# A change to a kernel

A Trainium2 kernel in raw Bass. Each change is traced through the code before it is run; then its result is given, and at the end why.

## The inputs

From the reference program:

~~~python
kernel_name = 'mk_metaformer_d4_conv_nchw256_r4_7619d2'
~~~

The reference program's inputs, by name, type and shape:

~~~text
x: float32 [16, 64, 24, 24]
L0_conv_w1: float32 [8, 64]
L0_conv_b1: float32 [8]
L0_conv_w2: float32 [64, 8]
L0_conv_b2: float32 [64]
L0_ffn_gate_w: float32 [64, 8]
L0_ffn_gate_b: float32 [8]
L0_ffn_W1: float32 [8, 64, 128]
L0_ffn_b1: float32 [8, 128]
L0_ffn_W2: float32 [8, 128, 64]
L0_ffn_b2: float32 [8, 64]
L1_conv_w1: float32 [8, 64]
L1_conv_b1: float32 [8]
L1_conv_w2: float32 [2, 128, 8]
L1_conv_b2: float32 [2, 128]
L1_ffn_Wr: float32 [64, 8]
L1_ffn_br: float32 [8]
L1_ffn_ln_g: float32 [8, 64]
L1_ffn_ln_b: float32 [8, 64]
L1_ffn_W1: float32 [8, 64, 256]
L1_ffn_b1: float32 [8, 256]
L1_ffn_W2: float32 [8, 256, 64]
L1_ffn_b2: float32 [8, 64]
L2_conv_w1: float32 [32, 64]
L2_conv_w2: float32 [64, 32]
L2_conv_w_enc: float32 [1, 64]
L2_conv_b_enc: float32 [1]
L2_ffn_router_w: float32 [8, 64]
L2_ffn_w1: float32 [8, 682, 64]
L2_ffn_w2: float32 [8, 64, 682]
L2_ffn_w3: float32 [8, 682, 64]
L3_conv_weight: float32 [64, 1, 3, 3]
L3_conv_bias: float32 [64]
L3_ffn_router_w: float32 [8, 64]
L3_ffn_w1: float32 [8, 682, 64]
L3_ffn_w2: float32 [8, 64, 682]
L3_ffn_w3: float32 [8, 682, 64]
~~~

## The kernel

This version passes the check below. Parts that the changes do not touch are left out, as marked.

~~~python
import numpy as np
import concourse.bass as bass
from concourse import mybir
from contextlib import ExitStack
FP32 = mybir.dt.float32
FP16 = mybir.dt.float16
I32 = mybir.dt.int32
ALU = mybir.AluOpType
ACT = mybir.ActivationFunctionType
AX = mybir.AxisListType
ds = bass.ds
B, C, HW = 16, 64, 24
PIX = HW * HW
P = 128
HALVES = 2
HB = B // HALVES
QS = HB // 2
NTOK = HB * PIX
NT = NTOK // P
QT = NT // 2
E, TOPK = 8, 2
ROWS = 256
SUB = ROWS // P
UNROLL = 4
INNER = 16
TILES = -(-((TOPK * NTOK + E * (ROWS - 1)) // ROWS) // UNROLL) * UNROLL
WORD = 7
MAXE = -(-NTOK // ROWS)
AHEAD = 3
WSCALE = 16.0
RW = 2 * C + 2
H0, H1, H2 = 128, 256, 682
CH = 114
NCH = 6
HP = NCH * CH
SPLIT = 3
NSP = 2 * SPLIT
TBANK = 4
TB = [(b * TBANK, min(QT, (b + 1) * TBANK)) for b in range(-(-QT // TBANK))]
EPS_C, EPS_T = 1e-6, 1e-5
BIG = 1e30
SPARSE = 2
SPAN = 4
NS = NT // SPAN
XB = 8
NXB = -(-NT // XB)
LN1, CONV, LN2, ROUTE, FIRST, WPREP, LAST = 0, 10, 50, 60, 90, 100, 999
CONV_STEPS = [37, 25, 15, 30]
FAR = 33632256.0
_K = {}
_at = 0
for _n, _w in (("ident", P), ("tri", P), ("blk", P), ("i2", C), ("haar", QT * QS * 4), ("ind", QT * QS),
               ("mask", 2), ("e8", E), ("k4", 4), ("dest", TOPK * NT), ("tile", TILES + WORD - UNROLL), ("thr", MAXE)):
    _K[_n] = (_at, _w)
    _at += _w
KCOLS = _at
def constants():
    k = np.zeros((P, KCOLS), np.float32)
    p = np.arange(P)
    def put(name, a):
        k[:, _K[name][0]:_K[name][0] + _K[name][1]] = np.asarray(a, np.float32).reshape(-1, _K[name][1])
# ... lines 62 to 73 left out
    put("mask", np.stack([p < P // 2, p >= P // 2], -1))
    dest = p[:, None] * NT + np.arange(NT)[None]
    put("dest", np.concatenate([dest + k * NTOK for k in range(TOPK)], 1))
    put("e8", (E - np.arange(E))[None])
    put("k4", (4 - np.arange(4))[None])
    put("tile", np.arange(TILES + WORD - UNROLL)[None] - 1)
    put("thr", (np.arange(MAXE) * ROWS)[None])
    return k
_S = {}
# ... lines 83 to 88 left out
SCOLS = _at
def token_major(x):
    a = x.reshape(HALVES, 2, QS, C, PIX).transpose(0, 2, 4, 1, 3).reshape(HALVES, QT, P, 2 * C)
    return np.ascontiguousarray(a.transpose(0, 2, 1, 3).reshape(HALVES, P, NT * C))
def image_major(t):
    a = t.reshape(HALVES, P, QT, 2, C).transpose(0, 2, 1, 3, 4).reshape(HALVES, QS, PIX, 2, C)
    return np.ascontiguousarray(a.transpose(0, 3, 1, 4, 2).reshape(B, C, HW, HW))
def small_table(w):
    t = np.zeros((P, SCOLS), np.float32)
    def put(name, rows, cols, a):
        at = _S[name][0]
        t[rows, at + cols.start:at + cols.stop] = a
# ... lines 101 to 128 left out
def bias_table(w):
    ln = [np.concatenate([w[f"L1_ffn_ln_{n}"].T] * 2, 0) for n in ("g", "b")]
    b1 = [w["L0_ffn_b1"].T, w["L1_ffn_b1"].reshape(2 * E, P).T]
    return np.ascontiguousarray(np.concatenate(b1 + ln, 1))
def out_bias(w):
    return np.ascontiguousarray(np.concatenate([w[f"L{l}_ffn_b2"].reshape(1, E * C) for l in (0, 1)], 1))
def narrow_experts(w, l):
    up = np.concatenate([w[f"L{l}_ffn_W1"].transpose(1, 0, 2).reshape(C, -1)] * 2, 0)
    w2 = w[f"L{l}_ffn_W2"].reshape(E, -1, P, C).transpose(2, 0, 1, 3).reshape(P, -1)
    return np.ascontiguousarray(np.concatenate([up, w2], 1))
def wide_experts(w, l):
    pad = HP - H2
    ups = []
    for n in ("w1", "w3"):
        u = np.pad(w[f"L{l}_ffn_{n}"], ((0, 0), (0, pad), (0, 0))).transpose(2, 0, 1).reshape(C, E * HP)
        ups.append(np.concatenate([u, u], 0))
    d = np.pad(w[f"L{l}_ffn_w2"], ((0, 0), (0, 0), (0, pad))).transpose(2, 0, 1).reshape(NCH, CH, E, C)
    return (np.ascontiguousarray(np.concatenate(ups, 1)),
            np.ascontiguousarray(d.transpose(1, 2, 0, 3).reshape(CH, E * NSP * C)))
class Woven:
    def __init__(self, steps):
        self.steps, self.at = steps, next(steps, None)
    def upto(self, stage):
        while self.at is not None and self.at <= stage:
            self.at = next(self.steps, None)
class Turn:
    def __init__(self):
        self.n = {}
    def __call__(self, sem, by=1):
        self.n[id(sem)] = self.n.get(id(sem), 0) + by
        return self.n[id(sem)]
def program(nc, I, out):
    ctx = ExitStack()
    with ctx:
        def sb(name, shape, dt=FP32):
            return ctx.enter_context(nc.sbuf_tensor(name, shape, dt))
        def sem(name):
            return ctx.enter_context(nc.semaphore(name))
        NL = 4
        rows_d = [[nc.dram_tensor(f"rows_{l}_{h}", [TILES * ROWS, RW // 2], I32).ap() for h in range(HALVES)] for l in range(SPARSE, NL)]
        y_d = [nc.dram_tensor(f"y_{h}", [TOPK * NTOK, C], FP32).ap() for h in range(HALVES)]
        K = sb("K", [P, KCOLS])
        S = sb("S", [P, SCOLS])
        x = [sb(f"x{h}", [P, NT, C]) for h in range(HALVES)]
        xn = sb("xn", [P, NT, C])
        tmp = sb("tmp", [P, NT, C])
        rowsb = [sb(f"rowsb{h}", [P, NT, RW], FP16) for h in range(HALVES)]
        w01 = sb("w01", [P, 2 * E * (H0 + H1)], FP16)
        wA = {0: w01[:, 0:E * H0], 1: w01[:, 2 * E * H0:2 * E * H0 + E * H1]}
        wB = {0: w01[:, E * H0:2 * E * H0], 1: w01[:, 2 * E * H0 + E * H1:]}
        wD = {0: sb("w0d", [P, E * 2 * C], FP16), 1: sb("w1d", [P, E * 4 * C], FP16)}
        bias = sb("bias_sb", [P, 5 * E])
        b1T = {0: bias[:, 0:E], 1: bias[:, E:3 * E]}
        lnT = bias[:, 3 * E:5 * E]
        gA, gB = sb("gA", [P, E * NCH * CH], FP16), sb("gB", [P, E * NCH * CH], FP16)
        uA, uB = sb("uA", [P, E * NCH * CH], FP16), sb("uB", [P, E * NCH * CH], FP16)
        dW = sb("dW", [CH, E * NSP * 2 * C], FP16)
        dV = dW[:, :].rearrange("p (k s c) -> p k s c", s=2, c=C)
        stage = [sb(f"stage{i}", [P, E * (H1 + 2 * C)]) for i in range(2)]
        id16, tri16, one16 = (sb(n, [P, P], FP16) for n in ("id16", "tri16", "one16"))
        onef = sb("onef", [P, 2])
        i15 = sb("i15", [P, C])
# ... lines 191 to 193 left out
        ex = sb("ex", [P, NT * E + NT])
        mt = sb("mt", [P, E * NT], FP16)
        incl = sb("incl", [P, E, NT])
        r8 = sb("r8", [P, 6, E])
        spare = tmp[:, :, :].rearrange("p t c -> p (t c)")
        cmp_ = spare[:, 0:E * MAXE]
        NEID = TILES + WORD - UNROLL
        eidf = spare[0:1, E * MAXE:(MAXE + NEID) * E]
        eidr = spare[0:1, (MAXE + NEID) * E:(MAXE + NEID) * E + NEID]
        eidw = spare[0:1, (MAXE + NEID) * E + NEID:(MAXE + NEID) * E + NEID + TILES // UNROLL]
        eid = [sb(f"eid{h}", [1, TILES // UNROLL], I32) for h in range(HALVES)]
        pos = [sb(f"pos{h}", [P, TOPK, NT], I32) for h in range(HALVES)]
        gts = [sb(f"gts{h}", [P, TOPK, NT]) for h in range(HALVES)]
        mx = tmp[:, 0:8, :].rearrange("p (k t) c -> p k t c", k=2)
        nsW = sb("nsW", [P, QS, C])
        sm = sb("sm", [P, 64])
        mid = sb("mid", [P, QS])
        gate = sb("gate", [P, QS])
        par = sb("par", [P, 4, QS])
        gx = sb("gx", [P, 4 * QS * C])
        srow = gx[0:1, :].rearrange("p (k c) -> p k c", k=2)
        nsA, nsY, nsZ = (gx[:, k * QS * C:(k + 1) * QS * C].rearrange("p (s c) -> p s c", c=C) for k in (1, 2, 3))
        xs = [sb(f"xs{i}", [P, SUB * RW], FP16) for i in range(UNROLL)]
        xT = [sb(f"xT{i}", [P, ROWS], FP16) for i in range(UNROLL)]
        ids = [sb(f"ids{h}", [P, TILES * SUB], I32) for h in range(HALVES)]
        land = sb("land", [P, NT, C])
        flat_land = land[:, :, :].rearrange("p t c -> p (t c)")
        gd = [flat_land[:, h * NT * E:(h + 1) * NT * E].rearrange("p (t e) -> p t e", e=E) for h in range(HALVES)]
        b2 = flat_land[0:1, 2 * NT * E:2 * NT * E + 2 * E * C].bitcast(FP16)
        b2p = flat_land[0:2, 2 * NT * E:2 * NT * E + E * C].bitcast(FP16)
        act = [sb(f"act{i}", [P, 2 * ROWS]) for i in range(2)]
        hb = [sb(f"hb{i}", [P, 2 * ROWS]) for i in range(2)]
        prod = act + hb
        hl = [sb(f"hl{i}", [P, 4 * ROWS], FP16) for i in range(SPLIT)]
        hid = hb
        NARROW_END = E * (H0 + C)
        NARROW = {0: E * (H0 + C), 1: E * (H1 + 2 * C)}
        up_in = {0: stage[0][:, 0:E * H0], 1: stage[1][:, 0:E * H1]}
        w2_in = {0: stage[0][:, E * H0:NARROW[0]], 1: stage[1][:, E * H1:NARROW[1]]}
        hid_hl = [t[:, :] for t in hl[0:2]] + [t[:, :].bitcast(FP16) for t in act]
        ybuf = sb("ysb", [P, UNROLL * SUB * C])
        ysb = [ybuf[:, i * SUB * C:(i + 1) * SUB * C] for i in range(UNROLL)]
        tg = [ybuf[:, i * SPAN * C:(i + 1) * SPAN * C] for i in range(2)]
        b2_in = stage[0][0:1, NARROW_END:NARROW_END + 2 * E * C]
        PW = HW + 2
        pad = w01[:, 0:2 * QS * PW * PW].bitcast(FP32).rearrange("p (s a b) -> p s a b", s=QS, a=PW)
        PB = [ctx.enter_context(nc.psum_tensor(f"bank{i}", [P, 512], FP32)) for i in range(8)]
        def kc(name, rows=P):
            return K[0:rows, _K[name][0]:_K[name][0] + _K[name][1]]
        def sc(name, p0=0, p1=P):
            return S[p0:p1, _S[name][0]:_S[name][0] + _S[name][1]]
        ident = kc("ident")
        PARTS = [(0, 4 * TBANK), (4 * TBANK, NT)]
        NP = len(PARTS)
        names = ("const_ld small_ld rows_zero x_ld0 x_ld1 dve_chain consts_done centred squared "
                 "var_ready std_ready xn_ready mixed_ready sums_ps rows_ready cov_ps diag_ready tr_ps normv_ready "
                 "norm_root ns_ready ns_ps col_ps v_ready hid_ps hid_ready gate_ps gate_ready gain_ps applied "
                 "pool_ps out4_ps out4_ready gate_wide par_ready band_ps band_ready z_ps z_ready t_ps t_done "
                 "split_hi logits_ps logit_shift exp_ready onehot_ready rank_ps pos_ready route_ready second_dest second_sent "
                 "xT_ps xT_done h_ps s_ready hp_ready y_grp y_done combined "
                 "stage_ld0 stage_ld1 stage_used w_hi w_lo gelu_ready prod_ready hi_ready conv_done res_ps stored "
                 "bias_ld b_done l1b_ps w01_done b2_ld b2_moved "
                 "split_lo xt_ps xt_done cnt_ps cnt_read gain_read res_read up_ps gelu_done lo_ready down_ps gated added").split()
        s = {n: sem(n) for n in names}
        xs_ld = [sem(f"xs_ld{i}") for i in range(UNROLL)]
        first_sent = [sem(f"first_sent{p}") for p in range(NP)]
        table_filled = [[sem(f"table_filled_{l}_{h}") for h in range(HALVES)] for l in range(SPARSE, NL)]
        y_in = [[sem(f"y_in_{h}_{p}") for p in range(NP)] for h in range(HALVES)]
        y_st = [sem(f"y_st{i}") for i in range(UNROLL)]
        block = ctx.enter_context(nc.Block())
        PIECES, UPW = 5, E // 2 * HP
        FILL = TILES * ROWS // P * (RW // 2)
        BLANK = NT * C // (RW // 2)
        NFILL = -(-FILL // (BLANK * (RW // 2)))
        G = 3
        NUNIT = NS * E
        def n_of(l, h):
            return l * HALVES + h
        def m_of(l, h):
            return (l - SPARSE) * HALVES + h
        def group_base(l, h):
            return m_of(l, h) * TILES * G
        def unit_base(l, h):
            return n_of(l, h) * NUNIT
        def slot_base(l, h):
            return NUNIT * (h if l == 0 else HALVES + 2 * h)
        def slots(l):
            return [(s8, e, c) for s8 in range(NS) for e in range(E) for c in range(l + 1)]
        def stages(l):
            first = [LN1 + k / 4 for k in range(8)] + [LN1 + k for k in range(2, 10)]
            return ((first if l > SPARSE else [LN1 + k for k in range(10)]) + [CONV + k for k in range(CONV_STEPS[l])] + [LN2 + k for k in range(10)]
                    + [ROUTE + k for k in range(26)])
        def weave(l, h):
            todo = stages((n_of(l, h) + 1) // HALVES)
            if (l, h) == (0, 0):
                todo += [FIRST + k for k in range(8)]
            if (l, h) == (1, 0):
                todo += [WPREP + k for k in range(3 * PIECES)]
            n = len(slots(l))
            used = n * 45 // 100 if (l, h) == (1, 1) else n - 4
            return [todo[min(len(todo), -(-(v + 1) * len(todo) // used)) - 1] for v in range(n)]
        def tile_base(l, h):
            return m_of(l, h) * TILES
        NSLOT = TILES * G
        def inner(l, h):
            if (l, h) == (NL - 1, 1):
                todo, begin, over = [LN1 + k / 4 for k in range(8)], 5 * G, 8 * G
            else:
                l2 = (n_of(l, h) + 1) // HALVES
                todo, begin, over = stages(l2), (G if l2 == SPARSE else 5 * G), INNER * G
            return [-1] * begin + [todo[min(len(todo), -(-(v + 1) * len(todo) // over)) - 1] for v in range(NSLOT - begin)]
        def inner_end(l, h):
            plan = inner(l, h)
            return plan.index(plan[-1]) // G
        LOOPS = TILES // UNROLL
        def experts(eng, h, i, tiles=range(-1, WORD - 1)):
            w = eng.value_load(eid[h][0:1, ds(i, 1)], min_val=0, max_val=E ** WORD - 1)
            return {k: eng.snap((w >> (3 * (k + 1))) & (E - 1), min_val=0, max_val=E - 1) for k in tiles}
        def split_base(l, h):
            return m_of(l, h) * TILES * SPLIT
        def hold(k, g):
            return prod[g]
        def wait_from(eng, semaphore, value):
            if not isinstance(value, int) or value > 0:
                eng.wait_ge(semaphore, value)
        def pieces(s4):
            m = s4 // 2
            mixed = mx[:, s4 % 2, 2 * m:2 * m + 2, :].rearrange("p q c -> p (q c)")
            if s4 % 2 == 0:
                return [pair(xn, 9 * m + k) for k in range(4)] + [mixed]
            return [mixed] + [pair(xn, 9 * m + 5 + k) for k in range(4)]
        def pair(t, j):
            return t[:, 2 * j:2 * j + 2, :].rearrange("p q c -> p (q c)")
        def words(h):
            return rowsb[h][:, :, :].rearrange("p t c -> p (t c)").bitcast(I32)
        def returned(l, h):
            free = xn if (l, h) == (NL - 1, 1) else land
            return [words(h).bitcast(FP32)[:, 0:NT * C].rearrange("p (t c) -> p t c", c=C), free[:, :, :]]
        def dest_column(h):
            return words(h).bitcast(FP32).rearrange("p (t c) -> p t c", c=RW // 2)[:, :, RW // 2 - 1]
        def gain_view(v):
            m, k = divmod(v, 3)
            t0 = 9 * m + (0, 4, 5)[k]
            return t0, t0 + (4, 1, 4)[k]
        BP = PB[7]
        @block.sync
        def _(sp):
            turn = Turn()
            sp.dma_start(x[0][:, :, :].rearrange("p t c -> p (t c)"), I["tokens"][0]).then_inc(s["x_ld0"], 16)
            sp.dma_start(K[:, :], I["konst"]).then_inc(s["const_ld"], 16)
            sp.dma_start(S[:, :], I["small"]).then_inc(s["small_ld"], 16)
            sp.dma_start(x[1][:, :, :].rearrange("p t c -> p (t c)"), I["tokens"][1]).then_inc(s["x_ld1"], 16)
            sp.dma_start(bias[:, :], I["bias"]).then_inc(s["bias_ld"], 16)
            sp.dma_start(b2_in, I["out_bias"]).then_inc(s["b2_ld"], 16)
            for l in (0, 1):
                sp.dma_start(stage[l][:, 0:NARROW[l]], I[f"narrow{l}"]).then_inc(s[f"stage_ld{l}"], 16)
            def load_stage(l, pieces):
                for k in pieces:
                    if l == 2 and k < 2:
                        sp.wait_ge(s["stage_used"], k + 1)
                    else:
                        sp.wait_ge(s["w_lo"], (l - 2) * PIECES + max(k - 1, 0))
                    if k < 4:
                        dst, src = stage[k % 2][:, 0:UPW], I[f"up{l}"][:, k * UPW:(k + 1) * UPW]
                    else:
                        dst, src = stage[k % 2][0:CH, 0:E * NCH * C], I[f"down{l}"]
                    sp.dma_start(dst, src).then_inc(s[f"stage_ld{k % 2}"], 16)
# ... lines 361 to 364 left out
            def moe(l, h):
                n, tb = m_of(l, h), tile_base(l, h)
                ahead = 2
                def load(t, i, k):
                    r = (k + t) % UNROLL
                    wait_from(sp, s["xT_done"], i * UNROLL + (tb + k + t - UNROLL + 1))
                    sp.dma_start(xs[r][:, :].bitcast(I32), rows_d[l - SPARSE][h][ds((i * UNROLL + (k + t)) * ROWS, ROWS), :].rearrange(
                        "(p s) c -> p (s c)", s=SUB)).then_inc(xs_ld[r], 16)
                sp.wait_ge(first_sent[0], 16 * PARTS[0][1] * (n + 1))
                sp.wait_ge(first_sent[1], 16 * (NT - PARTS[0][1]) * (n + 1))
# ... lines 375 to 381 left out
                def body(i, last=False):
                    for k in range(UNROLL):
                        if not (last and k + ahead >= UNROLL):
                            load(UNROLL + ahead, i, k)
# ... lines 386 to 389 left out
            def bring(l, h):
                for k in range(UNROLL):
                    sp.wait_ge(y_st[k], 16 * SUB * LOOPS * (m_of(l, h) + 1))
                if (l, h) != (NL - 1, 1):
                    wait_from(sp, s["combined"], NP * m_of(l, h))
                for p, (t0, t1) in enumerate(PARTS):
                    for k in range(TOPK):
                        src = y_d[h][k * NTOK:(k + 1) * NTOK, :].rearrange("(p t) c -> p t c", p=P)[:, t0:t1, :]
                        sp.dma_start(returned(l, h)[k][:, t0:t1, :], src).then_inc(y_in[h][p], 16)
            for l in range(SPARSE, NL):
                if l == 3:
                    load_stage(3, range(1, PIECES))
                for h in range(HALVES):
                    moe(l, h)
                bring(l, 1)
            for h in range(HALVES):
                for p, (t0, t1) in enumerate(PARTS):
                    sp.wait_ge(s["combined"], NP * m_of(NL - 1, h) + p + 1)
                    sp.dma_start(out[h].rearrange("p (t c) -> p t c", c=C)[:, t0:t1, :], x[h][:, t0:t1, :]
                                 ).then_inc(s["stored"], 16)
            sp.wait_ge(s["stored"], 16 * NP * HALVES)
        @block.gpsimd
        def _(pool):
            blank = land[:, :, :].rearrange("p t c -> p (t c)")[:, 0:BLANK * (RW // 2)]
            pool.memset(blank, 0.0).then_inc(s["rows_zero"], 1)
            pool.memset(onef[:, :], 1.0).then_inc(s["rows_zero"], 1)
            pool.wait_ge(s["rows_zero"], 2)
            pool.memset(blank.rearrange("p (r c) -> p r c", c=RW // 2)[:, :, RW // 2 - 1], FAR).then_inc(s["rows_zero"], 1)
            pool.wait_ge(s["rows_zero"], 3)
            for h in range(HALVES):
                pool.wait_ge(s[f"x_ld{h}"], 16)
            for l in range(SPARSE, NL):
                for h in range(HALVES):
                    flat = rows_d[l - SPARSE][h].rearrange("(p r) c -> p (r c)", p=P)
                    for c0 in range(0, FILL, BLANK * (RW // 2)):
                        w = min(BLANK * (RW // 2), FILL - c0)
                        pool.dma_start(flat[:, c0:c0 + w], blank.bitcast(I32)[:, 0:w]
                                       ).then_inc(table_filled[l - SPARSE][h], 16)
            def scatter(l, h):
                n = m_of(l, h)
                pool.wait_ge(table_filled[l - SPARSE][h], 16 * NFILL)
                pool.wait_ge(s["pos_ready"], n + 1)
                def send(k, j, sent):
                    pool.indirect_dma_start(rows_d[l - SPARSE][h], bass.IndirectOffsetOnAxis(pos[h][:, k, j:j + 1], 0),
                                            words(h)[:, j * RW // 2:(j + 1) * RW // 2], None).then_inc(sent, 16)
                for p, (t0, t1) in enumerate(PARTS):
                    for j in range(t0, t1):
                        send(0, j, first_sent[p])
                        yield
                for p, (t0, t1) in enumerate(PARTS):
                    pool.wait_ge(first_sent[p], 16 * (t1 - t0) * (n + 1))
                    pool.tensor_copy(dest_column(h)[:, t0:t1], kc("dest")[:, NT + t0:NT + t1]).then_inc(s["second_dest"], 1)
                    pool.wait_ge(s["second_dest"], NP * n + p + 1)
                    for j in range(t0, t1):
                        send(1, j, s["second_sent"])
                        yield
            def back(l, h, aside):
                todo, begin = TOPK * NT, inner_end(l, h) - 1
                left = TILES - begin
                for t in range(TILES):
                    k = t - begin
                    for _ in range((k + 1) * todo // left - k * todo // left if k >= 0 else 0):
                        next(aside, None)
                    pool.wait_ge(s["y_done"], tile_base(l, h) + t + 1)
                    for u in range(SUB):
                        pool.indirect_dma_start(y_d[h], bass.IndirectOffsetOnAxis(ids[h][:, t * SUB + u:t * SUB + u + 1], 0),
                                                ysb[t % UNROLL][:, u * C:(u + 1) * C], None, bounds_check=TOPK * NTOK - 1,
                                                oob_is_err=False).then_inc(y_st[t % UNROLL], 16)
                for _ in aside:
                    pass
            def dense(l, h, aside, begin):
                ub = unit_base(l, h)
                for u in range(NUNIT):
                    s8 = u // E
                    xv = x[h][:, s8 * SPAN:(s8 + 1) * SPAN, :].rearrange("p t c -> p (t c)")
                    pool.wait_ge(s["gated"], ub + u + 1)
                    wait_from(pool, s["added"], ub + u)
                    pool.tensor_tensor(xv, xv, tg[u % 2], ALU.add).then_inc(s["added"], 1)
                    if u >= begin:
                        next(aside, None)
                        next(aside, None)
            placed = weave(1, 1).index(next(k for k in weave(1, 1) if k >= ROUTE + 20)) // 2 + 4
            first = scatter(SPARSE, 0)
            for l in range(SPARSE):
                for h in range(HALVES):
                    dense(l, h, first, placed if (l, h) == (1, 1) else NUNIT)
            for l in range(SPARSE, NL):
                for _ in first:
                    pass
                back(l, 0, scatter(l, 1))
                first = scatter(l + 1, 0) if l + 1 < NL else iter(())
                back(l, 1, first)
        @block.scalar
        def _(a):
            turn = Turn()
            def ln(base):
                for p, (t0, t1) in enumerate(PARTS):
                    yield base + 2 + p
                    a.wait_ge(s["centred"], turn(s["centred"]))
                    a.activation(tmp[:, t0:t1, :], xn[:, t0:t1, :], ACT.Square).then_inc(s["squared"], 1)
                yield base + 7
                a.wait_ge(s["var_ready"], turn(s["var_ready"]))
                a.activation(st[:, 3, :], st[:, 2, :], ACT.Sqrt).then_inc(s["std_ready"], 1)
            def relu(hr, b1):
                a.wait_ge(s["hid_ps"], turn(s["hid_ps"]))
                if b1 is None:
                    a.activation(mid[0:hr, :], BP[0:hr, 0:QS], ACT.Relu).then_inc(s["hid_ready"], 1)
                else:
                    a.activation(mid[0:hr, :], BP[0:hr, 0:QS], ACT.Relu, bias=b1[0:hr, :]).then_inc(s["hid_ready"], 1)
            def sigmoid(b2):
                a.wait_ge(s["gate_ps"], turn(s["gate_ps"]))
                if b2 is None:
                    a.activation(gate[:, :], BP[:, 0:QS], ACT.Sigmoid).then_inc(s["gate_ready"], 1)
                else:
                    a.activation(gate[:, :], BP[:, 0:QS], ACT.Sigmoid, bias=b2).then_inc(s["gate_ready"], 1)
            def conv0():
                yield CONV + 8
                a.wait_ge(s["normv_ready"], turn(s["normv_ready"]))
                a.activation(sm[:, 12:16], sm[:, 8:12], ACT.Sqrt).then_inc(s["norm_root"], 1)
                yield CONV + 28
                relu(16, sc("c0b1"))
                yield CONV + 30
                sigmoid(sc("c0b2"))
            def conv1():
                yield CONV + 3
                relu(16, sc("c1b1"))
                yield CONV + 5
                a.wait_ge(s["out4_ps"], turn(s["out4_ps"]))
                for k in range(4):
                    ins = a.activation(par[:, k, :], BP[:, k * QS:(k + 1) * QS], ACT.Sigmoid, bias=sc("c1b2")[:, k:k + 1])
                ins.then_inc(s["out4_ready"], 1)
            def conv2():
                yield CONV + 3
                a.wait_ge(s["z_ps"], turn(s["z_ps"]))
                a.activation(sm[:, 16:32], BP[:, 0:16], ACT.Sigmoid, bias=sc("c2be")).then_inc(s["z_ready"], 1)
                yield CONV + 6
                relu(C, None)
                yield CONV + 8
                sigmoid(None)
            def conv3():
                yield from ()
            def prep(l, h):
# ... lines 532 to 537 left out
                for p, (t0, t1) in enumerate(PARTS):
                    yield ROUTE + p
                    a.wait_ge(s["xn_ready"], 2 * NP * n_of(l, h) + NP + p + 1)
                    a.activation(rowsb[h][:, t0:t1, 0:C], xn[:, t0:t1, :], ACT.Copy).then_inc(s["split_hi"], 1)
                yield ROUTE + 14
                a.wait_ge(s["logit_shift"], n_of(l, h) + 1)
                a.activation(ex[:, :], ex[:, :], ACT.Exp).then_inc(s["exp_ready"], 1)
                if l < SPARSE:
                    for b in range(NXB):
                        t0, t1 = b * XB, min(NT, (b + 1) * XB)
                        yield ROUTE + 16 + 2 * b
                        a.wait_ge(s["xt_ps"], turn(s["xt_ps"]))
                        src = BP[:, :].bitcast(FP16)[:, 0:(t1 - t0) * P].rearrange("p (t c) -> p t c", c=P)
                        a.activation(rowsb[h][:, t0:t1, 0:P], src, ACT.Copy).then_inc(s["xt_done"], 1)
            def wprep(l):
                for k in range(PIECES):
                    yield WPREP + 3 * k
                    a.wait_ge(s[f"stage_ld{k % 2}"], 16 * turn(s[f"stage_ld{k % 2}"]))
                    if k < 4:
                        dst = (gA, uA)[k // 2][:, k % 2 * UPW:(k % 2 + 1) * UPW]
                        src = stage[k % 2][:, 0:UPW]
                    else:
                        dst = dV[:, :, 0, :]
                        src = stage[0][0:CH, 0:E * NSP * C].rearrange("p (k c) -> p k c", c=C)
                    a.activation(dst, src, ACT.Copy, scale=WSCALE).then_inc(s["w_hi"], 1)
            def first_weights(l):
                yield FIRST + 4
                if l == 0:
                    a.wait_ge(s["stage_ld0"], 16 * turn(s["stage_ld0"]))
                    a.wait_ge(s["b2_ld"], 16)
                    for k in range(SPARSE):
                        for h in range(HALVES):
                            a.wait_ge(table_filled[k][h], 16 * NFILL)
                    a.activation(b2[:, 0:2 * E * C], b2_in, ACT.Copy, scale=WSCALE)
                else:
# ... lines 573 to 591 left out
            def moe(l, h, aside):
# ... lines 593 to 595 left out
                def silu(i, k, g):
                    q = k * G + g
                    w = i * (UNROLL * G) + (gb + q)
                    a.wait_ge(s["h_ps"], w + 1)
                    wait_from(a, s["hp_ready"], i * (UNROLL * SPLIT) + (sb_ + (k - 1) * SPLIT + g + 1))
                    a.activation(hold(k, g)[0:CH, :], PB[q % 2][0:CH, :], ACT.Silu, scale=1.0 / WSCALE
                                 ).then_inc(s["s_ready"], 1)
                def high(i, k, g):
                    w = i * (UNROLL * G) + (gb + k * G + g)
                    a.wait_ge(s["prod_ready"], w + 1)
                    wait_from(a, s["y_grp"], w + 1 - G)
                    a.activation(hl[g][0:CH, 0:2 * ROWS], hold(k, g)[0:CH, :], ACT.Copy).then_inc(s["hi_ready"], 1)
                def take(i, k, t):
                    r = (k + t) % UNROLL
                    a.wait_ge(s["xT_ps"], i * UNROLL + (tb + k + t + 1))
                    dest = xs[r][:, :].bitcast(FP32).rearrange("p (s c) -> p s c", s=SUB)[:, :, RW // 2 - 1]
                    a.activation(ids[h][:, ds((i * UNROLL + (k + t)) * SUB, SUB)], dest, ACT.Copy)
                    a.activation(xT[r][:, :], PB[6][:, :].bitcast(FP16)[:, 0:ROWS], ACT.Copy
                                 ).then_inc(s["xT_done"], 1)
                def body(i, first=False, last=False):
                    for k in range(UNROLL):
                        for g in range(G):
                            silu(i, k, g)
                            if g > 0:
                                high(i, k, g - 1)
                            elif k > 0:
                                high(i, k - 1, G - 1)
                            elif not first:
                                high(i - 1, UNROLL - 1, G - 1)
                            if g == 1 and not (last and k + 2 >= UNROLL):
                                take(i, k, 2)
# ... lines 627 to 636 left out
            def after(l, h):
                if (l, h) == (NL - 1, 1):
                    return
                yield from prep(*divmod(n_of(l, h) + 1, HALVES))
                if (l, h) == (0, 0):
                    yield from first_weights(1)
                if (l, h) == (1, 0):
                    yield from wprep(2)
# ... lines 645 to 656 left out
        def _(v):
            turn = Turn()
            def link(ins):
                ins.then_inc(s["dve_chain"], 1)
                v.wait_ge(s["dve_chain"], turn(s["dve_chain"]))
            def bc(ap, m):
                return ap.unsqueeze(2).broadcast_to([ap.shape[0], ap.shape[1], m])
            def bt(ap, m):
                return ap.unsqueeze(1).broadcast_to([ap.shape[0], m, ap.shape[1]])
            def combine(l, h, p):
                t0, t1 = PARTS[p]
# ... lines 668 to 713 left out
            def gained(dst, src, m, op):
                v.wait_ge(s["gain_ps"], turn(s["gain_ps"]))
                for k in range(3 * m, 3 * m + 3):
                    t0, t1 = gain_view(k)
                    g = BP[:, (k % 3) * P:(k % 3 + 1) * P]
                    g = g.unsqueeze(1).broadcast_to([P, t1 - t0, P])
                    d = dst[:, 2 * t0:2 * t1, :].rearrange("p (t q) c -> p t (q c)", q=2)
                    r = src[:, 2 * t0:2 * t1, :].rearrange("p (t q) c -> p t (q c)", q=2)
                    ins = v.tensor_tensor(d, r, g, op)
                ins.then_inc(s["gain_read"], 1)
                v.wait_ge(s["gain_read"], turn(s["gain_read"]))
            def add_to(h):
                v.tensor_tensor(x[h][:, :, :], x[h][:, :, :], tmp[:, :, :], ALU.add).then_inc(s["applied"], 1)
                v.wait_ge(s["applied"], turn(s["applied"]))
            def apply_gate(h, at):
                yield at
                v.wait_ge(s["gate_ready"], turn(s["gate_ready"]))
                v.tensor_copy(gx[:, 0:QS * C].rearrange("p (k c) -> p k c", c=C), bc(gate[:, :], C)).then_inc(s["gate_wide"], 1)
                for m in range(2):
                    yield at + 2 + 2 * m
                    gained(tmp, xn, m, ALU.mult)
                yield at + 5
                add_to(h)
# ... lines 737 to 813 left out
                def sk(c):
                    return sm[:, c:c + 16].rearrange("p (s k) -> p s k", k=4)
# ... lines 816 to 826 left out
            def tr_out(dst_flat, at):
                for b, (j0, j1) in enumerate(TB):
                    yield at + 2 * b + 1
                    v.wait_ge(s["t_ps"], turn(s["t_ps"]))
                    v.tensor_copy(dst_flat[:, j0 * P:j1 * P], BP[:, 0:(j1 - j0) * P]).then_inc(s["t_done"], 1)
# ... lines 832 to 864 left out
            def top(src, mask, m):
                link(v.tensor_tensor(eq[:, :, :], src, bc(m, E), ALU.is_equal))
                link(v.tensor_tensor(eq[:, :, :], eq[:, :, :], bt(kc("e8"), NT), ALU.mult))
                link(v.tensor_reduce(st[:, 7, :], eq[:, :, :], AX.X, ALU.max))
                link(v.tensor_tensor(mask[:, :, :], eq[:, :, :], bc(st[:, 7, :], E), ALU.is_equal))
            def route(l, h):
# ... lines 871 to 910 left out
                if l < SPARSE:
# ... lines 912 to 914 left out
                    if n_of(l, h) < HALVES:
                        for k in range(NL - SPARSE):
                            for q in range(HALVES):
                                v.wait_ge(table_filled[k][q], 16 * NFILL)
                    v.tensor_scalar(gd[h], lg[:, :, :], 1.0 / WSCALE, None, ALU.mult).then_inc(s["route_ready"], 1)
                    v.wait_ge(s["route_ready"], n_of(l, h) + 1)
                    return
                link(v.tensor_copy(dest_column(h), kc("dest")[:, 0:NT]))
# ... lines 923 to 962 left out
            def prep(l, h):
                yield from ln(LN1, EPS_C, l, h)
                yield from (conv0, conv1, conv2, conv3)[l](h)
                yield from ln(LN2, EPS_T, l, h)
                yield from route(l, h)
# ... lines 968 to 980 left out
            def moe(l, h, aside):
                n, tb, gb = m_of(l, h), tile_base(l, h), group_base(l, h)
                plan = inner(l, h)
                def evict(i, k):
                    t = i * UNROLL + (tb + k)
                    v.wait_ge(s["y_grp"], i * (UNROLL * G) + (gb + (k + 1) * G))
                    wait_from(v, y_st[k], i * (16 * SUB) + 16 * SUB * LOOPS * n)
                    y = ysb[k][:, :].rearrange("p (u c) -> p u c", u=SUB)
                    src = PB[4 + k % 2][:, 0:SUB * 2 * C].rearrange("p (u s c) -> p u c s", u=SUB, s=2)
                    ins = v.tensor_reduce(y, src, AX.X, ALU.add)
                    ins.then_inc(s["y_done"], 1)
                sb_ = split_base(l, h)
                def product(i, k, g):
                    q = k * G + g
                    p = hold(k, g)[0:CH, :]
                    v.wait_ge(s["s_ready"], i * (UNROLL * G) + (gb + q + 1))
                    v.tensor_tensor(p, PB[2 + q % 2][0:CH, :], p, ALU.mult).then_inc(s["prod_ready"], 1)
                def low(i, k, g):
                    v.wait_ge(s["hi_ready"], i * (UNROLL * SPLIT) + (sb_ + k * SPLIT + g + 1))
                    v.tensor_tensor(hl[g][0:CH, 2 * ROWS:4 * ROWS], hold(k, g)[0:CH, :], hl[g][0:CH, 0:2 * ROWS], ALU.subtract
                                    ).then_inc(s["hp_ready"], 1)
# ... lines 1002 to 1046 left out
                def low(k):
                    w = vb + k
                    p = hid_hl[w % 4]
                    v.wait_ge(s["gelu_done"], w + 1)
                    v.tensor_tensor(p[:, SPAN * P:2 * SPAN * P], hid[w % 2][:, 0:SPAN * P], p[:, 0:SPAN * P], ALU.subtract
                                    ).then_inc(s["lo_ready"], 1)
                def gated(k):
                    s8, e, c = todo[k]
                    u = s8 * E + e
                    v.wait_ge(s["down_ps"], vb + k + 1)
                    wait_from(v, s["added"], ub + u - 1)
                    g = gd[h][:, s8 * SPAN:(s8 + 1) * SPAN, e]
                    v.tensor_tensor(tg[u % 2].rearrange("p (t c) -> p t c", c=C),
                                    PB[3 + (ub + u) % 3][:, 0:SPAN * C].rearrange("p (t c) -> p t c", c=C), bc(g, C), ALU.mult
                                    ).then_inc(s["gated"], 1)
# ... lines 1062 to 1068 left out
            def joined(l, h):
                for p in range(NP):
                    yield LN1 + p
                    yield from combine(l, h, p)
            def after(l, h):
                if (l, h) == (NL - 1, 1):
                    yield from joined(NL - 1, 0)
                    return
                yield from prep(*divmod(n_of(l, h) + 1, HALVES))
                if (l, h) == (0, 0):
                    yield from first_weights(1)
                if (l, h) == (1, 0):
                    yield from wprep()
# ... lines 1082 to 1085 left out
            v.tensor_scalar(i15[:, :], kc("i2"), 1.5, None, ALU.mult).then_inc(s["consts_done"], 1)
            v.wait_ge(s["rows_zero"], 2)
            v.wait_ge(s["consts_done"], 1)
            Woven(prep(0, 0)).upto(LAST)
# ... lines 1090 to 1100 left out
        def _(pe):
            turn = Turn()
            counted = {"t_done": 0, "res_read": 0, "gain_read": 0}
            def wait_part(n, norm, j):
                for p, (t0, _) in enumerate(PARTS):
                    if 2 * j == t0:
                        pe.wait_ge(s["xn_ready"], NP * (2 * n + norm) + p + 1)
            def transposes(src, at, n=None, norm=0, freed="t_done"):
                for b, (j0, j1) in enumerate(TB):
                    yield at + 2 * b
                    if n is not None:
                        wait_part(n, norm, j0)
                    if b >= 1:
                        pe.wait_ge(s[freed], counted[freed] + b)
                    for j in range(j0, j1):
                        ins = pe.transpose(BP[:, (j - j0) * P:(j - j0 + 1) * P], src(j), ident)
                    ins.then_inc(s["t_ps" if freed == "t_done" else "res_ps"], 1)
                counted[freed] += len(TB) if freed == "t_done" else len(TB) - 1
# ... lines 1119 to 1136 left out
                def product(col, a_, b_):
                    for s4 in range(QS):
                        for q in range(2):
                            r = slice(q * C, (q + 1) * C)
                            ins = pe.matmul(BP[r, col + s4 * C:col + (s4 + 1) * C], a_[r, s4, :], b_[r, s4, :], start=True, stop=True)
                    return ins
# ... lines 1143 to 1162 left out
            def hidden(c, hr):
                pe.wait_ge(s["v_ready"], turn(s["v_ready"]))
                pe.matmul(BP[0:hr, 0:QS], sc(f"{c}w1"), sm[:, 20:24], start=True, stop=True).then_inc(s["hid_ps"], 1)
            def spread(src, kind, m):
                for part in range(3):
                    if part == 1:
                        at = (kind * QS + 2 * m) * C
                        lhs = gx[:, at:at + P]
                    else:
                        col = 2 * m + part // 2
                        lhs = src[:, col:col + 1].broadcast_to([P, P])
                    ins = pe.matmul(BP[:, part * P:(part + 1) * P], lhs, ident, start=True, stop=True)
                ins.then_inc(s["gain_ps"], 1)
                counted["gain_read"] += 1
# ... lines 1177 to 1189 left out
            def sums(n, cols, w):
                for j in range(QT):
                    wait_part(n, 0, j)
                    ins = pe.matmul(BP[:, 0:w], pair(xn, j), kc(cols)[:, j * w:(j + 1) * w], start=(j == 0), stop=(j == QT - 1))
                return ins
# ... lines 1195 to 1213 left out
            def conv2(n):
                yield CONV
                sums(n, "haar", QS * 4).then_inc(s["band_ps"], 1)
                yield CONV + 2
                pe.wait_ge(s["band_ready"], turn(s["band_ready"]))
                pe.matmul(BP[:, 0:16], wencb[:, :], sm[:, 0:16], start=True, stop=True).then_inc(s["z_ps"], 1)
                yield from gate_tail("c2", C, CONV + 5)
            def conv3(n):
                yield from transposes(lambda j: pair(xn, j), CONV, n, 0)
                yield CONV + 20
                pe.wait_ge(s["t_done"], counted["t_done"])
                pe.wait_ge(s["conv_done"], turn(s["conv_done"]))
                flat = tmp[:, :, :].rearrange("p t c -> p (t c)")
                yield from transposes(lambda j: flat[:, j * P:(j + 1) * P], CONV + 20, freed="res_read")
            def route(l, h):
# ... lines 1229 to 1244 left out
                else:
# ... lines 1246 to 1248 left out
                    for b in range(NXB):
# ... lines 1250 to 1252 left out
                        for t_ in range(b * XB, min(NT, (b + 1) * XB)):
                            ins = pe.transpose(BP[:, :].bitcast(FP16)[:, (t_ - b * XB) * P:(t_ - b * XB + 1) * P],
                                               rowsb[h][:, t_, 0:P], id16[:, :])
                        ins.then_inc(s["xt_ps"], 1)
            def prep(l, h):
                n = n_of(l, h)
                yield CONV
                if n > 0:
                    pe.wait_ge(s["route_ready"], n)
                    pe.wait_ge(s["xt_done"], NXB * min(n, SPARSE * HALVES))
                if l == 0:
                    pe.wait_ge(s["small_ld"], 16)
                    pe.wait_ge(s["xn_ready"], NP * (2 * n + 1))
                yield from (conv0, conv1, conv2, conv3)[l](n)
                yield from route(l, h)
            def dense(l, h, aside):
                vb, ub, plan, todo = slot_base(l, h), unit_base(l, h), weave(l, h), slots(l)
                width = (H0, H1)[l]
                def up(k):
                    s8, e, c = todo[k]
                    w, at = vb + k, e * width + c * P
                    wait_from(pe, s["gelu_done"], w - 2)
                    src = rowsb[h][:, s8 * SPAN:(s8 + 1) * SPAN, 0:P]
                    pe.matmul(PB[w % 3][:, :], wA[l][:, at:at + P], src, start=True, stop=False)
                    pe.matmul(PB[w % 3][:, :], wB[l][:, at:at + P], src, start=False, stop=True).then_inc(s["up_ps"], 1)
# ... lines 1278 to 1300 left out
                    if k + 2 < len(todo):
                        up(k + 2)
                    down(k)
                    aside.upto(plan[k])
                aside.upto(LAST)
            def moe(l, h, aside):
                n, tb, gb = m_of(l, h), tile_base(l, h), group_base(l, h)
                g_ = G
                plan = inner(l, h)
                def turn_rows(i, k, t):
                    r = (k + t) % UNROLL
                    pe.wait_ge(xs_ld[r], i * 16 + 16 * (LOOPS * n + 1 + (k + t) // UNROLL))
                    wait_from(pe, s["xT_done"], i * UNROLL + (tb + k + t))
                    bank = PB[6][:, :].bitcast(FP16)
                    for u in range(SUB):
                        ins = pe.transpose(bank[:, u * P:(u + 1) * P], xs[r][:, u * RW:u * RW + P], id16[:, :])
                    ins.then_inc(s["xT_ps"], 1)
                def up23(i, k, g, e):
                    q = k * g_ + g
                    if g == 0:
                        pe.wait_ge(s["xT_done"], i * UNROLL + (tb + k + 1))
                    wait_from(pe, s["prod_ready"], i * (UNROLL * g_) + (gb + q - 1))
                    for c in range(2):
                        for w, bank in (((gA, gB), q % 2), ((uA, uB), 2 + q % 2)):
                            o = slice(c * ROWS, (c + 1) * ROWS)
                            at = ds(e * (NCH * CH) + (2 * g + c) * CH, CH)
                            pe.matmul(PB[bank][0:CH, o], w[0][:, at], xT[k][:, :], start=True, stop=False)
                            ins = pe.matmul(PB[bank][0:CH, o], w[1][:, at], xT[k][:, :], start=False, stop=True)
                    ins.then_inc(s["h_ps"], 1)
                def down23(i, k, g, e):
                    pe.wait_ge(s["hp_ready"], i * (UNROLL * SPLIT) + (split_base(l, h) + k * SPLIT + g + 1))
                    y = PB[4 + k % 2]
                    for c in range(2):
                        w = dW[:, ds(e * (NSP * 2 * C) + (2 * g + c) * 2 * C, 2 * C)]
                        for u in range(SUB):
                            col = c * ROWS + u * P
                            o = u * 2 * C
                            pe.matmul(y[:, o:o + 2 * C], hl[g][0:CH, col:col + P], w,
                                      start=(g == 0 and c == 0 and u == 0), stop=False, skip_group_check=True)
                            ins = pe.matmul(y[:, o:o + C], hl[g][0:CH, 2 * ROWS + col:2 * ROWS + col + P],
                                            w[:, 0:C], start=False, stop=(g == G - 1 and c == 1), skip_group_check=True)
                    ins.then_inc(s["y_grp"], 1)
# ... lines 1343 to 1365 left out
            def first_weights():
                yield FIRST
                pe.wait_ge(s["bias_ld"], 16)
                pe.wait_ge(s["stage_ld1"], 16)
                for e in range(E):
                    for c in range(2):
                        at = e * H1 + c * P
                        ins = pe.matmul(PB[6][:, 2 * e + c:2 * e + c + 1], stage[1][0:C, at:at + P], lnT[0:C, E + e:E + e + 1],
                                        start=True, stop=True)
                ins.then_inc(s["l1b_ps"], 1)
            def after(l, h):
                if (l, h) == (NL - 1, 1):
                    return
                yield from prep(*divmod(n_of(l, h) + 1, HALVES))
                if (l, h) == (0, 0):
                    yield from first_weights()
# ... lines 1382 to 1390 left out
def kernel(**inputs):
# ... lines 1392 to 1402 left out
    for name, arr in arrays.items():
        aps[name] = nc.dram_tensor(name, arr.shape, mybir.dt.from_np(arr.dtype), kind="ExternalInput").ap()
    out = nc.dram_tensor("out", (HALVES, P, NT * C), FP32, kind="ExternalOutput").ap()
# ... lines 1406 to 1409 left out
~~~

## The check

Each version is built for the chip and then run in the instruction-level simulator with its race detector on. The run must end, and the outputs must be finite and agree with the reference within bounds. A version can fail by a data race, a semaphore race, a deadlock, NaN or inf, wrong values, a read of memory that it has not written, or a refusal by the build. The simulator fills memory that was never written with NaN and refuses most reads of bytes that still belong to an earlier tile.

## Change 1, to the kernel above

~~~diff
--- before.py
+++ after.py
@@ -29,6 +29,7 @@
 AHEAD = 3
 WSCALE = 16.0
 RW = 2 * C + 2
+RS = 80
 H0, H1, H2 = 128, 256, 682
 CH = 114
 NCH = 6
@@ -165,14 +166,15 @@
         def sem(name):
             return ctx.enter_context(nc.semaphore(name))
         NL = 4
-        rows_d = [[nc.dram_tensor(f"rows_{l}_{h}", [TILES * ROWS, RW // 2], I32).ap() for h in range(HALVES)] for l in range(SPARSE, NL)]
+        rows_d = [[nc.dram_tensor(f"rows_{l}_{h}", [TILES * ROWS, RS], I32).ap() for h in range(HALVES)] for l in range(SPARSE, NL)]
         y_d = [nc.dram_tensor(f"y_{h}", [TOPK * NTOK, C], FP32).ap() for h in range(HALVES)]
         K = sb("K", [P, KCOLS])
         S = sb("S", [P, SCOLS])
         x = [sb(f"x{h}", [P, NT, C]) for h in range(HALVES)]
         xn = sb("xn", [P, NT, C])
         tmp = sb("tmp", [P, NT, C])
-        rowsb = [sb(f"rowsb{h}", [P, NT, RW], FP16) for h in range(HALVES)]
+        rowsw = [sb(f"rowsb{h}", [P, NT * RW + 2 * RS - RW], FP16) for h in range(HALVES)]
+        rowsb = [r[:, 0:NT * RW].rearrange("p (t c) -> p t c", c=RW) for r in rowsw]
         w01 = sb("w01", [P, 2 * E * (H0 + H1)], FP16)
         wA = {0: w01[:, 0:E * H0], 1: w01[:, 2 * E * H0:2 * E * H0 + E * H1]}
         wB = {0: w01[:, E * H0:2 * E * H0], 1: w01[:, 2 * E * H0 + E * H1:]}
@@ -213,7 +215,7 @@
         gx = sb("gx", [P, 4 * QS * C])
         srow = gx[0:1, :].rearrange("p (k c) -> p k c", k=2)
         nsA, nsY, nsZ = (gx[:, k * QS * C:(k + 1) * QS * C].rearrange("p (s c) -> p s c", c=C) for k in (1, 2, 3))
-        xs = [sb(f"xs{i}", [P, SUB * RW], FP16) for i in range(UNROLL)]
+        xs = [sb(f"xs{i}", [P, SUB * 2 * RS], FP16) for i in range(UNROLL)]
         xT = [sb(f"xT{i}", [P, ROWS], FP16) for i in range(UNROLL)]
         ids = [sb(f"ids{h}", [P, TILES * SUB], I32) for h in range(HALVES)]
         land = sb("land", [P, NT, C])
@@ -262,9 +264,9 @@
         y_st = [sem(f"y_st{i}") for i in range(UNROLL)]
         block = ctx.enter_context(nc.Block())
         PIECES, UPW = 5, E // 2 * HP
-        FILL = TILES * ROWS // P * (RW // 2)
-        BLANK = NT * C // (RW // 2)
-        NFILL = -(-FILL // (BLANK * (RW // 2)))
+        FILL = TILES * ROWS // P * RS
+        BLANK = NT * C // RS
+        NFILL = -(-FILL // (BLANK * RS))
         G = 3
         NUNIT = NS * E
         def n_of(l, h):
@@ -325,12 +327,12 @@
         def pair(t, j):
             return t[:, 2 * j:2 * j + 2, :].rearrange("p q c -> p (q c)")
         def words(h):
-            return rowsb[h][:, :, :].rearrange("p t c -> p (t c)").bitcast(I32)
+            return rowsw[h][:, :].bitcast(I32)
         def returned(l, h):
             free = xn if (l, h) == (NL - 1, 1) else land
             return [words(h).bitcast(FP32)[:, 0:NT * C].rearrange("p (t c) -> p t c", c=C), free[:, :, :]]
         def dest_column(h):
-            return words(h).bitcast(FP32).rearrange("p (t c) -> p t c", c=RW // 2)[:, :, RW // 2 - 1]
+            return words(h)[:, 0:NT * RW // 2].bitcast(FP32).rearrange("p (t c) -> p t c", c=RW // 2)[:, :, RW // 2 - 1]
         def gain_view(v):
             m, k = divmod(v, 3)
             t0 = 9 * m + (0, 4, 5)[k]
@@ -410,19 +412,19 @@
             sp.wait_ge(s["stored"], 16 * NP * HALVES)
         @block.gpsimd
         def _(pool):
-            blank = land[:, :, :].rearrange("p t c -> p (t c)")[:, 0:BLANK * (RW // 2)]
+            blank = land[:, :, :].rearrange("p t c -> p (t c)")[:, 0:BLANK * RS]
             pool.memset(blank, 0.0).then_inc(s["rows_zero"], 1)
             pool.memset(onef[:, :], 1.0).then_inc(s["rows_zero"], 1)
             pool.wait_ge(s["rows_zero"], 2)
-            pool.memset(blank.rearrange("p (r c) -> p r c", c=RW // 2)[:, :, RW // 2 - 1], FAR).then_inc(s["rows_zero"], 1)
+            pool.memset(blank.rearrange("p (r c) -> p r c", c=RS)[:, :, RW // 2 - 1], FAR).then_inc(s["rows_zero"], 1)
             pool.wait_ge(s["rows_zero"], 3)
             for h in range(HALVES):
                 pool.wait_ge(s[f"x_ld{h}"], 16)
             for l in range(SPARSE, NL):
                 for h in range(HALVES):
                     flat = rows_d[l - SPARSE][h].rearrange("(p r) c -> p (r c)", p=P)
-                    for c0 in range(0, FILL, BLANK * (RW // 2)):
-                        w = min(BLANK * (RW // 2), FILL - c0)
+                    for c0 in range(0, FILL, BLANK * RS):
+                        w = min(BLANK * RS, FILL - c0)
                         pool.dma_start(flat[:, c0:c0 + w], blank.bitcast(I32)[:, 0:w]
                                        ).then_inc(table_filled[l - SPARSE][h], 16)
             def scatter(l, h):
@@ -431,7 +433,7 @@
                 pool.wait_ge(s["pos_ready"], n + 1)
                 def send(k, j, sent):
                     pool.indirect_dma_start(rows_d[l - SPARSE][h], bass.IndirectOffsetOnAxis(pos[h][:, k, j:j + 1], 0),
-                                            words(h)[:, j * RW // 2:(j + 1) * RW // 2], None).then_inc(sent, 16)
+                                            words(h)[:, j * RW // 2:j * RW // 2 + RS], None).then_inc(sent, 16)
                 for p, (t0, t1) in enumerate(PARTS):
                     for j in range(t0, t1):
                         send(0, j, first_sent[p])
@@ -608,7 +610,7 @@
                 def take(i, k, t):
                     r = (k + t) % UNROLL
                     a.wait_ge(s["xT_ps"], i * UNROLL + (tb + k + t + 1))
-                    dest = xs[r][:, :].bitcast(FP32).rearrange("p (s c) -> p s c", s=SUB)[:, :, RW // 2 - 1]
+                    dest = xs[r][:, :].bitcast(FP32).rearrange("p (s c) -> p s c", c=RS)[:, :, RW // 2 - 1]
                     a.activation(ids[h][:, ds((i * UNROLL + (k + t)) * SUB, SUB)], dest, ACT.Copy)
                     a.activation(xT[r][:, :], PB[6][:, :].bitcast(FP16)[:, 0:ROWS], ACT.Copy
                                  ).then_inc(s["xT_done"], 1)
@@ -1313,7 +1315,7 @@
                     wait_from(pe, s["xT_done"], i * UNROLL + (tb + k + t))
                     bank = PB[6][:, :].bitcast(FP16)
                     for u in range(SUB):
-                        ins = pe.transpose(bank[:, u * P:(u + 1) * P], xs[r][:, u * RW:u * RW + P], id16[:, :])
+                        ins = pe.transpose(bank[:, u * P:(u + 1) * P], xs[r][:, u * 2 * RS:u * 2 * RS + P], id16[:, :])
                     ins.then_inc(s["xT_ps"], 1)
                 def up23(i, k, g, e):
                     q = k * g_ + g
~~~

### Trace

1. The diff, in order.
- `RS = 80`: the new row pitch in 4-byte words. `RW = 130` fp16 is 65 words and stays.
- `rows_d`: four DRAM tables, row width 65 -> 80 words.
- `rowsw`/`rowsb`: storage becomes flat, NT*RW + 2*RS - RW fp16, and `rowsb` becomes a 3-D view of the front.
- `xs`: four buffers, 260 -> 320 fp16 each.
- `FILL`, `BLANK`, `NFILL`: recomputed with RS, which touches the `table_filled` waits.
- `words`, `dest_column`: views of the flat storage.
- Pool `blank`, the FAR memset and the fill loop: pitch RS.
- `send`: source slice 65 -> 80 words, so it passes the row's end.
- `take` and `turn_rows`: pitch RS inside `xs`.

2. Constants. NTOK = 8*576 = 4608 and NT = 36. (9216 + 2040)/256 rounds up to 44, a multiple of 4, so TILES = 44. PARTS are (0,16) and (16,36).

3. Table fill. `FILL` = 88*80 = 7040 words per partition. `BLANK` = 2304//80 = 28, so the blank is 2240 words. `NFILL` = ceil(7040/2240) = 4. The loop gives c0 = 0, 2240, 4480, 6720 with w = 2240, 2240, 2240, 320. That is four DMAs and 64 on each `table_filled` semaphore, and the waits use `16 * NFILL` = 64. Every c0 is a multiple of 80, so column 64 of each DRAM row receives FAR and columns 65 to 79 receive zero. The old values were 3 DMAs and 48, and both sides move together.

4. Does anyone depend on the part of `land` that is no longer blanked (2240 to 2274)? `gd` covers words 0 to 575 and `b2` covers 576 to 1599. The printed writers of both wait for all `table_filled` semaphores. `returned` uses `land` as a DMA destination before it is read. No printed line reads the dropped words unwritten.

5. Storage shapes. Each `rowsw` has 4680 + 30 = 4710 fp16, or 2355 words. It is even, so the bitcast to I32 is whole. `dest_column` takes `0:NT * RW // 2` = 0:2340, which is 36*65, and column 64. `returned` takes 0:2304. The ACT write `rowsb[h][:, t0:t1, 0:C]` and the PE reads `rowsb[h][:, t_, 0:P]` keep a row pitch of 130 fp16, so those addresses do not move. The view steps partitions only in dim 0, as the Trainium skill's SBUF page asks.

6. The send, by trips. j = 0 reads words 0 to 79: row 0 and the first 15 words of row 1. j = 15 reads 975 to 1054, into row 16 (1040 to 1104). j = 35 reads 2275 to 2354, exactly to the end of the 2355-word tensor. Nothing is out of bounds. The source [128, 80] matches the table row of 80.

7. Is row j+1 written when row j is sent? Both passes start after `pool.wait_ge(s["pos_ready"], n + 1)`. This same wait already had to cover row 35 and row 16 for their own sends, which follow with no further wait in pass 0. The borrowed words 0 to 14 are the fp16 high values of row j+1, so the wait covers them too.

8. Does a borrowed read race with the destination-column copy? `tensor_copy(dest_column(h)[:, t0:t1], ...)` for part 1 writes words 1104, 1169 and onward. In flight may be `send(1, 15)`, reading 975 to 1054. These are disjoint. The part 0 copy writes words 64 to 1039 at step 65, while unfinished pass-0 part-1 sends read from 1040 up. These are disjoint as well. Part 1's copy waits for all 20 of its pass-0 sends, and pass-0 part-0 sends were waited for before. The DMA page states that the full increment means all data landed, so those reads are over.

9. The tail. Words 2340 to 2354 of each `rowsw` are the 15 added words. Which instruction writes them? `rowsb` stops at 2340, `dest_column` at 2340 and `returned` at 2304. No hunk adds a memset, and unchanged lines naming `rowsb` cannot reach past its view. `words(h)` could in a hidden line, but no printed line does so. So sends k = 0 and k = 1 with j = 35 copy 15 never-written words per partition into DRAM, columns 65 to 79.

10. Do those bytes reach a value? The SP load copies full rows, 160 words, into `xs`, as int32. `turn_rows` reads fp16 0 to 127 and 320//2 = 160 to 287, the first 64 words of each packed row. `take` reads word 64 and word 144. Words 65 to 79 and 145 to 159 are read by neither. Both DMAs that carry the NaN fill are typed I32 on both sides: `rows_d` is I32, `words` is a bitcast to I32 and `xs` is bitcast to I32. No float instruction meets them, so no NaN can arise in arithmetic. What remains is whether a plain copy of unwritten bytes is refused as such. The printed lines do not settle it.

11. Loader shapes. `rows_d[...][ds(.., 256), :]` rearranged "(p s) c -> p (s c)" is [128, 160] words, and `xs` is 320 fp16 = 160 words. `take` splits 160 by c = 80 into s = 2, which gives [128, 2] to match the two `ids` columns. Unwritten slots carry FAR in word 64, so they exceed `bounds_check=TOPK * NTOK - 1` and are dropped, as before.

12. Reuse of rows by later writers. `bring` writes words 0 to 2303 of `words(h)` after all `y_st` counts, and these follow the expert loop's loads. The printed wait lines of SP `moe` cover `first_sent`. The `second_sent` wait lies in lines left out. The borrowed words belong to the same DMAs as the row's own words, so any wait that ends those DMAs protects both. No semaphore count on the sends changes: one DMA each, 16.

13. Space. `rowsw` grows by 60 bytes each and `xs` by 120 bytes each, 600 bytes in all. SCOLS and three allocation lines are left out, so the total cannot be formed, and the growth is small.

14. Weighing. Counts, shapes, pitches and orders all agree. The riskiest new access is `words(h)[:, j * RW // 2:j * RW // 2 + RS]` at j = 35, which copies 15 unwritten words. It stays in bounds because of the added `2 * RS - RW`, and `xs[r][:, u * 2 * RS:u * 2 * RS + P]` together with column `RW // 2 - 1` keeps the copied bytes away from arithmetic. The forecast is a pass, with a real chance that the unwritten tail is refused where it is read.

Verdict before the run: it passes the check (chance of passing: 62 in 100).

### Result

The version read memory that it had not written, or went out of bounds.

~~~text
RuntimeError: Attempt to read data for sbuf tensor rowsb0 (id: 12) accessed memory that's partially uninitialized
~~~

## Trying a fix

Step 9 found it: `rowsb0` is `rowsw[0]`, and the j = 35 sends read words 2340 to 2354 of it, which nothing writes. Those 15 words are the message's uninitialized part. `rowsw[1]` has the same gap. Both tails need one write, finished before any send.

~~~diff
--- before.py
+++ after.py
@@ -419,4 +419,7 @@
             pool.memset(blank.rearrange("p (r c) -> p r c", c=RS)[:, :, RW // 2 - 1], FAR).then_inc(s["rows_zero"], 1)
             pool.wait_ge(s["rows_zero"], 3)
+            for h in range(HALVES):
+                pool.memset(rowsw[h][:, NT * RW:NT * RW + 2 * RS - RW], 0.0).then_inc(s["rows_zero"], 1)
+            pool.wait_ge(s["rows_zero"], 3 + HALVES)
             for h in range(HALVES):
                 pool.wait_ge(s[f"x_ld{h}"], 16)
~~~

Each memset writes fp16 elements 4680 to 4709, exactly the 15 words past row 35, and Pool waits for count 5 before it issues any send. No printed writer reaches the tail, so it stays zero. The two new increments follow Pool's wait for 3, so waits for 2 or 3 stay sound. No space is added. The main risk is a left-out line using `rows_zero`, or a second fault hidden behind the first. Chance of passing: 87 in 100.

The patched version passed the check.

The pass bears out the reading of words 2340 to 2354, which the message itself does not print; the version was not run on a chip. The patch removes what the check refused and gives up no part of the change. By the printed code no later instruction uses the tail's copy, so the patch alters no result and only quiets the check. "which nothing writes" holds for the printed lines only, and rests on the left-out ones. The wait for 5 also stands before the table fills, which do not read the tails, so it orders slightly more than the sends need.

## Why change 1 failed

The stated check refuses a read of memory never written. The error and the passing patch show that a DMA source counts as such a read, even when nobody uses the copied bytes. Before the change each send took exactly the 65 words of its own row, so the slice at j = 35 ended at word 2339, where the written data ends.

On a chip the stray words would land in table columns 65 to 79. `turn_rows` reads words 0 to 63 of each row and `take` reads word 64, so by the printed code only the checker objects (not run).

The trace in hindsight. Step 9 found the real cause. Step 10 went wrong in weighing it. It showed that the words reach no arithmetic, then said that "The printed lines do not settle it", and step 14 forecast a pass. The stated check already lists "a read of memory that it has not written" as a failure separate from "NaN or inf". Typing both sides of the DMA as I32 answers the NaN question only. The send's source slice set beside the end of `rowsb` pointed to the failure before the run.

The recount of four further points holds: four fill DMAs and 64 per `table_filled` semaphore, 160 words per `xs` partition, the disjoint ranges of step 8, and 600 bytes of growth.

To carry over. When a DMA's source slice is widened past the data into added padding, find the writer of every padded word at the last index; under this check an unwritten source word fails even if no later instruction uses its copy.
